# A change to a kernel

A Trainium2 kernel in raw Bass. Each change is traced through the code before it is run; then its result is given, and at the end why.

## The inputs

From the reference program:

~~~python
kernel_name = 'mk_cond_resid_d4_seqx_r2_3bbf1d'
~~~

The reference program's inputs, by name, type and shape:

~~~text
x: float32 [128, 128, 2048]
cond_128: float32 [128, 128]
fside_S_0: float32 [128]
L0_cond_weight: float32 [128, 32, 9]
L0_cond_c_weight: float32 [128, 128]
L1_cond_W0: float32 [128, 128]
L1_cond_b0: float32 [128]
L1_cond_W1: float32 [128, 128]
L1_cond_b1: float32 [128]
L1_cond_W2: float32 [128, 8]
L1_cond_b2: float32 [8]
L1_cond_weight: float32 [8, 128, 128, 1]
L1_cond_bias_k: float32 [8, 128]
L2_cond_weight: float32 [128, 32, 9]
L2_cond_c_weight: float32 [128, 128]
L3_cond_W0: float32 [128, 128]
L3_cond_b0: float32 [128]
L3_cond_W1: float32 [128, 128]
L3_cond_b1: float32 [128]
L3_cond_W2: float32 [128, 8]
L3_cond_b2: float32 [8]
L3_cond_weight: float32 [8, 128, 128, 1]
L3_cond_bias_k: float32 [8, 128]
~~~

## The kernel

This version passes the check below. Parts that the changes do not touch are left out, as marked.

~~~python
from contextlib import ExitStack
import concourse.bass as bass
from concourse import mybir
F32 = mybir.dt.float32
ALU = mybir.AluOpType
ACT = mybir.ActivationFunctionType
AX = mybir.AxisListType
P = 128
GROUPS = 4
CG = P // GROUPS
PH = 4
PAR = 2
BLOCK = PH * PAR
BANK = 512
PB = 2
PRODUCTS = 4
SPREAD = 4
WARMING = 8
EYE_ROW = 1
ONLY_EVEN, BOTH, SIGNED, ONLY_ODD = range(PRODUCTS)
PROD_ORDER = (BOTH, SIGNED, ONLY_EVEN, ONLY_ODD)
A, B_HALF = 0, 1
LOWER, UPPER = slice(0, P // 2), slice(P // 2, P)
LEADING, TRAILING = (0, 1), (2, 3)
CONV_SIGNALS = 8
COPIES = 3
def conditioned_layers(nc, x, wide, bias_k, b2, experts, expert_rows, conv_w, out):
    B, C, L = x.shape
    PAIRS = B // PB
    EXPERTS = bias_k.shape[0]
    R = L // BLOCK
    ROW = R + 1
    XROW = L + BLOCK
    T = PB * ROW
    HALF = PH * T + 1
    SLICE = P * P // PH
    SETS = SLICE // BANK
    LEAD = 2
    assert C == P and B == P and PB * R == BANK and PAR * R == BANK and PAIRS > 4
    mix_dram = [nc.dram_tensor(f"mix_dram{m}", (B, P * P), F32).ap() for m in range(2)]
    with ExitStack() as ctx:
        def sb(name, shape, dtype=F32):
            return ctx.enter_context(nc.sbuf_tensor(name, shape, dtype))
        def sem(name):
            return ctx.enter_context(nc.semaphore(name))
# ... lines 46 to 51 left out
        outb = sb("outb", [P, PB, L])
        mixw = [sb(f"mixw{m}", [P, PB, GROUPS, P]) for m in range(2)]
        prod_w = [sb(f"prod_w{v}", [P, PRODUCTS, PH, P]) for v in range(2)]
        bias_table = sb("bias_table", [P, B + 2 * LEAD * PB, 2])
        bias_now = sb("bias_now", [P, (LEAD + 1) * PB, 2])
# ... lines 57 to 64 left out
        psum = ctx.enter_context(nc.psum_tensor("psum", [P, 2, 4, BANK], F32))
        rows = [diff2[:].rearrange("p n c -> p (n c)")[:, 0:SLICE], outb[:].rearrange("p b l -> p (b l)")]
        staging = y[1][:].rearrange("p j g b r -> p j (g b r)").rearrange("p j (r c) -> p j r c", r=PH)
        early = y[0][:].rearrange("p j g b r -> p (j g b r)").rearrange("p (n c) -> p n c", n=4)
        expert_sb = [early[:, m].rearrange("p (k o) -> p k o", k=EXPERTS) for m in range(2)]
        weighted = [early[:, 2 + m].rearrange("p (k o) -> p k o", k=EXPERTS) for m in range(2)]
        centre_taps = [mixw[v][:].rearrange("p b g o -> p (b g o)")[:, 0:BANK].rearrange("p (s c) -> p s c", s=PH)
                       for v in range(2)]
        homes = [shared[1][:, 0], shared[1][:, 1], early[:, 0:2].rearrange("p n c -> p (n c)"),
                 early[:, 2:4].rearrange("p n c -> p (n c)"), staging[:, 0], staging[:, 1],
                 shared[0][:, 0], shared[0][:, 1], rows[0][:, 0:PH * BANK], rows[0][:, PH * BANK:],
                 outb[:, 0, :], outb[:, 1, :]]
        homes = [h if len(h.shape) == 3 else h.rearrange("p (r c) -> p r c", r=PH) for h in homes]
        AHEAD = 14
        home_of = list(range(10)) + [0, 1, 4, 5, 10, 11]
        LAST_IN_SHARED, LAST_IN_Y, LAST_IN_DIFF = ((6, 7), (10, 11)), ((2, 3), (12, 13)), (8, 9)
        ATT_BANK = ((A, 0), (A, 1))
        wide_at = [0]
        def field(cols):
            wide_at[0] += cols
            return wide_sb[:, wide_at[0] - cols:wide_at[0]]
        emb_sb, eye_sb, small_eye, fside_sb = field(B), field(P), field(CG), field(1)
        ctx_sb = [field(P) for _ in range(2)]
        par = [{"w0": field(P), "w1": field(P), "w2": field(EXPERTS), "b0": field(1), "b1": field(1)}
# ... lines 89 to 112 left out
        bias_pe = sem("bias_pe")
        bias_ready = sem("bias_ready")
        agg_pe = sem("agg_pe")
        agg_taken = {"act": sem("agg_taken_act"), "dve": sem("agg_taken_dve")}
        agg_stored = [sem(f"agg_stored{j}") for j in range(2 * SETS)]
        picked = sem("picked")
        x_loaded = sem("x_loaded")
        diff_ready = [sem(f"diff_ready{v}") for v in range(2)]
        conv_done = [sem(f"conv_done{v}") for v in range(2)]
        shared_ready = [sem(f"shared_ready{v}") for v in range(2)]
        sums_taken = [sem(f"sums_taken{v}") for v in range(2)]
        y_ready = [sem(f"y_ready{v}") for v in range(2)]
        mix_loaded = [sem(f"mix_loaded{m}") for m in range(2)]
        mix_done = [sem(f"mix_done{m}") for m in range(2)]
        x2_ready = sem("x2_ready")
        x2_upper = sem("x2_upper")
        out_upper = sem("out_upper")
        agg_part = sem("agg_part")
        sums_part = sem("sums_part")
        y_part = sem("y_part")
        out_ready = sem("out_ready")
        out_stored = [sem(f"out_stored{b}") for b in range(PB)]
        SMALL_LOADS = 16 * 2
        MIX_LOADS = 16 * PH
        def half_of(j):
            return A if j == 1 else j % 2
        HALVED = (2, 3, 4, 5, 6)
        def taken(j):
            return agg_taken["act"], j + 1
        def upper_taken(j):
            return agg_taken["dve"], HALVED.index(j) + 1
        def same_home_before(j):
            return max(k for k in range(j) if home_of[k] == home_of[j])
        def load_x_on(queue, n):
            for b in range(PB):
                queue.dma_start(xin[:, b * XROW + PH:b * XROW + PH + L], x[PB * n + b]).then_inc(x_loaded, 16)
        def load_mix_on(queue, m, n, home=None):
            home = m if home is None else home
            src = mix_dram[m].rearrange("b (g i o) -> i b g o", g=GROUPS, i=CG)
            for r in range(PH):
                queue.dma_start(mixw[home][CG * r:CG * (r + 1)], src[:, bass.ds(PB * n, PB)]
                                ).then_inc(mix_loaded[home], 16)
        def whole(i):
            return isinstance(i, int)
        def pipeline(eng, step):
            step(0)
            step(1)
            with nc.Fori(2, PAIRS - 2, engines=[eng.engine], hint_back_edge=True) as i:
                step(i)
            for i in range(PAIRS - 2, PAIRS + 2):
                step(i)
        def has_front(i):
            return not (whole(i) and i >= PAIRS)
        def has_middle(i):
            return not (whole(i) and not 1 <= i <= PAIRS)
        def has_back(i):
            return not (whole(i) and i < 2)
        def has_next(i):
            return not (whole(i) and i + 1 >= PAIRS)
        def diff_of(v, kind):
            if v == 0:
                return diff0[:, PROD_ORDER.index(kind)]
            return {BOTH: diff2[:, 0], SIGNED: diff2[:, 1], ONLY_EVEN: diff0[:, 0], ONLY_ODD: diff0[:, 1]}[kind]
        def x2_of(b, phases):
            into = x2[:].rearrange("p (j c) -> p j c", j=PAR)[:, :, 0:PH * T]
            into = into.rearrange("p j (r b m) -> p j r b m", r=PH, b=PB)[:, :, phases, b, 0:R]
            return into, psum[:, b, :, :].rearrange("p r (j m) -> p j r m", j=PAR)[:, :, phases]
        def out_of(b, phases):
            return (outb[:, b, :].rearrange("p (m j r) -> p m j r", j=PAR, r=PH)[:, :, :, phases],
                    psum[:, b, :, :].rearrange("p r (j m) -> p m j r", j=PAR)[:, :, :, phases])
        block = ctx.enter_context(nc.Block())
        @block.sync
        def _(sp):
            def load_taps(v):
                for d, into in enumerate((prod_w[v][:, ONLY_EVEN], centre_taps[v], prod_w[v][:, ONLY_ODD])):
                    sp.dma_start(into, conv_w[v][:, d]).then_inc(taps_loaded[v], 16)
            def load_rows(m):
                sp.wait_ge(rows_clear[m], 1)
                for at, given in ((slice(0, P, SPREAD), slice(0, P // SPREAD)),
                                  (slice(EYE_ROW, P, CG), slice(P // SPREAD, P // SPREAD + PH))):
                    into = rows[m][at, :].rearrange("q (n c) -> q n c", n=SETS)
                    sp.dma_start(into, expert_rows[m][:, given].rearrange("n q c -> q n c")
                                 ).then_inc(rows_loaded[m], 16)
            def columns_of(m, j):
                return mix_dram[m].rearrange("b (r c) -> b r c", r=PH)[:, :, j * BANK:(j + 1) * BANK]
            sp.wait_ge(par_loaded, 16)
            load_rows(0)
            load_taps(0)
            load_x_on(sp, 0)
            load_rows(1)
            def store_agg(j):
                m, part = divmod(j, SETS)
                sp.wait_ge(*taken(j))
                if j in HALVED:
                    sp.wait_ge(*upper_taken(j))
                if j == AHEAD:
                    sp.wait_ge(agg_part, 1)
                sp.dma_start(columns_of(m, part), homes[home_of[j]]).then_inc(agg_stored[j], 16)
            for j in range(SETS):
                store_agg(j)
# ... lines 213 to 215 left out
                sp.wait_ge(agg_stored[j], 16)
            load_mix_on(sp, 0, 0)
            sp.wait_ge(diff_ready[0], PRODUCTS)
            load_x_on(sp, 1)
            for j in range(SETS, AHEAD):
                store_agg(j)
            def step(i):
                if whole(i) and i == 0:
                    for j in range(AHEAD, 2 * SETS):
                        store_agg(j)
                if whole(i) and i == 1:
                    for j in range(SETS, 2 * SETS):
                        sp.wait_ge(agg_stored[j], 16)
                    sp.wait_ge(taps_ready, 2)
                    load_mix_on(sp, 1, 0)
                if whole(i) and i == PAIRS:
                    sp.wait_ge(mix_done[0], PB * PAIRS)
                    load_mix_on(sp, 1, PAIRS - 1, home=0)
                if has_back(i):
                    for b in range(PB):
                        if whole(i) and i == PAIRS + 1 and b == PB - 1:
                            sp.wait_ge(out_ready, PB * PAIRS)
                            sp.wait_ge(out_upper, 1)
                            sp.dma_start(out[B - 1, :, L // 2:L], outb[:, b, L // 2:L]).then_inc(out_stored[b], 16)
                            continue
                        sp.wait_ge(out_ready, PB * (i - 2) + b + 1)
                        sp.dma_start(out[PB * (i - 2) + b], outb[:, b, :]).then_inc(out_stored[b], 16)
                    if has_front(i):
                        sp.wait_ge(mix_done[1], PB * (i - 1))
                        load_mix_on(sp, 1, i - 1)
                if not (whole(i) and i + 2 >= PAIRS):
                    sp.wait_ge(diff_ready[0], PRODUCTS * (i + 2))
                    load_x_on(sp, i + 2)
                if has_next(i):
                    sp.wait_ge(mix_done[0], PB * (i + 1))
                    load_mix_on(sp, 0, i + 1)
            pipeline(sp, step)
            for b in range(PB):
                sp.wait_ge(out_stored[b], 16 * (PAIRS + b))
        @block.gpsimd
        def _(pool):
            pool.memset(rows[1], 0.0).then_inc(rows_clear[1], 1)
            for b in range(PB):
                pool.memset(xin[:, b * XROW:b * XROW + PH], 0.0)
                e = pool.memset(xin[:, b * XROW + PH + L:(b + 1) * XROW], 0.0)
            e.then_inc(edges_clear, 1)
            pool.memset(x2[:], 0.0).then_inc(x2_clear, 1)
            pool.wait_ge(par_loaded, 16)
            step = [0]
            def done(ins):
                step[0] += 1
                ins.then_inc(taps_step, 1)
                pool.wait_ge(taps_step, step[0])
            for v in range(2):
                middle = centre_taps[v]
                w = prod_w[v]
                pool.wait_ge(taps_loaded[v], 16 * 3)
                if v == 1:
                    pool.wait_ge(diff_ready[0], PRODUCTS)
                for s in range(PH):
                    centre = middle[:, s, CG * s:CG * (s + 1)]
                    pool.tensor_tensor(centre, centre, small_eye, ALU.add)
                done(pool.tensor_tensor(w[:, SIGNED], w[:, ONLY_EVEN], w[:, ONLY_ODD], ALU.add))
                pool.tensor_scalar(middle, middle, 0.5, None, ALU.mult)
                done(pool.tensor_scalar(w[:, SIGNED], w[:, SIGNED], 0.5, None, ALU.mult))
                done(pool.tensor_tensor(w[:, BOTH], w[:, SIGNED], middle, ALU.add))
                pool.tensor_tensor(w[:, SIGNED], middle, w[:, SIGNED], ALU.subtract).then_inc(taps_ready, 1)
        @block.tensor
        def _(pe):
# ... lines 285 to 303 left out
            def bias_through_experts(m):
                pe.wait_ge(experts_loaded[m], 16)
                for n in range(2):
                    mm = pe.matmul(psum[:, B_HALF, 2 * m + n, :], hid[m]["beta"][:],
                                   expert_sb[m][:, PH * n:PH * (n + 1), :], start=True, stop=True)
                mm.then_inc(through_pe, 1)
            bias_through_experts(0)
            for m in range(2):
                pe.wait_ge(att_ready, 1 + m)
                half, bank = ATT_BANK[m]
                for r in range(PH):
                    mm = pe.matmul(psum[CG * r:CG * (r + 1), half, bank, 0:B],
                                   hid[m]["att"][:].rearrange("b k f -> b (k f)"), eye_sb,
                                   start=True, stop=True)
                mm.then_inc(mlp_pe, 1)
            def finish_bias(m):
                pe.wait_ge(blended, m + 1)
                into = psum[:, B_HALF, 2 * m, 0:B]
                pe.matmul(into, hid[m]["h"][:], eye_sb, start=True, stop=False)
                pe.matmul(into, eye_sb, hid[m]["beta"][:], start=False, stop=False)
                pe.matmul(into, bias_k_sb[:, m, :], hid[m]["att_t"][0:CG, :], start=False, stop=True
                          ).then_inc(bias_pe, 1)
            def aggregate(m, j, half):
                for r in range(PH):
                    mm = pe.matmul(psum[:, half, r, :], hid[m]["att_t"][CG * r:CG * (r + 1), :],
                                   rows[m][CG * r:CG * (r + 1), j * BANK:(j + 1) * BANK],
                                   start=True, stop=True)
                mm.then_inc(agg_pe, 1)
            pe.wait_ge(att_t_ready, 2)
            pe.wait_ge(rows_loaded[0], 16 * 2)
# ... lines 334 to 350 left out
            def nothing():
                pass
            def conv_tile(v, kind, half, s, g, cols, start=False, stop=False):
                at = slice(CG * g, CG * (g + 1))
                moving = diff_of(v, kind).rearrange("p (s b m) -> p s b m", s=PH, b=PB)[at, s, :, 0:R]
                return pe.matmul(psum[cols, half, g, :], prod_w[v][at, kind, s, cols], moving,
                                 start=start, stop=stop, skip_group_check=True)
            def wide_set(v, kind, half, s, groups, start=False, stop=False):
                for g in groups:
                    for cols in (LOWER, UPPER):
                        mm = conv_tile(v, kind, half, s, g, cols, start, stop)
                return mm
            def divided_set(v, s, groups, halves):
                for g in groups:
                    mm = conv_tile(v, ONLY_EVEN, halves[0], s, g, LOWER, stop=s == 1)
                    other = conv_tile(v, ONLY_ODD, halves[1], s + 2, g, UPPER)
                return mm
            def conv(v, n, a_free, b_free, diffs, late, halves=(A, B_HALF), second=nothing, odd=None):
                A, B_HALF = halves
# ... lines 370 to 379 left out
                wide_set(v, BOTH, A, 1, TRAILING)
                wide_set(v, BOTH, A, 3, LEADING).then_inc(conv_done[v], 1)
                wide_set(v, BOTH, A, 2, TRAILING)
                sem_b, count_b = b_free
                pe.wait_ge(diff_ready[v], diffs[1])
                pe.wait_ge(sem_b, count_b)
                wide_set(v, SIGNED, B_HALF, 0, LEADING, start=True)
                wide_set(v, BOTH, A, 3, TRAILING).then_inc(conv_done[v], 1)
                for s in range(1, PH):
                    mm = wide_set(v, SIGNED, B_HALF, s, LEADING)
                    if s == PH - 1:
                        mm.then_inc(conv_done[v], 1)
                    wide_set(v, SIGNED, B_HALF, s - 1, TRAILING, start=s == 1)
                pe.wait_ge(diff_ready[v], diffs[2])
                pe.wait_ge(shared_ready[v], COPIES * n + 1)
                wide_set(v, ONLY_EVEN, A, 3, LEADING)
                wide_set(v, SIGNED, B_HALF, 3, TRAILING).then_inc(conv_done[v], 1)
                wide_set(v, ONLY_EVEN, A, 2, LEADING)
                wide_set(v, ONLY_EVEN, A, 3, TRAILING)
                pe.wait_ge(shared_ready[v], COPIES * n + 2)
                if odd is not None:
                    pe.wait_ge(diff_ready[v], odd)
                divided_set(v, 0, LEADING, halves)
                wide_set(v, ONLY_EVEN, A, 2, TRAILING)
                divided_set(v, 1, LEADING, halves).then_inc(conv_done[v], 1)
                pe.wait_ge(shared_ready[v], COPIES * n + 3)
                divided_set(v, 0, TRAILING, halves)
                wide_set(v, ONLY_ODD, B_HALF, 0, LEADING)
                divided_set(v, 1, TRAILING, halves).then_inc(conv_done[v], 1)
                wide_set(v, ONLY_ODD, B_HALF, 1, LEADING, stop=True).then_inc(conv_done[v], 1)
                wide_set(v, ONLY_ODD, B_HALF, 0, TRAILING)
            def conv_tail(v, half=B_HALF):
                wide_set(v, ONLY_ODD, half, 1, TRAILING, stop=True).then_inc(conv_done[v], 1)
            def mix_set(m, half, b, g, rows_at, home=None):
                home = m if home is None else home
                for r in rows_at:
                    at = slice(CG * r, CG * (r + 1))
                    for cols in (LOWER, UPPER):
                        mm = pe.matmul(psum[cols, half, r, :], mixw[home][at, b, g, cols], y[home][at, :, g, b, :],
                                       start=g == 0, stop=g == GROUPS - 1)
                return mm
            def mix(m, n, a_free, a_free_trailing, b_free, late, parts=False):
                if parts:
                    pe.wait_ge(y_part, 2)
                else:
                    pe.wait_ge(y_ready[m], 2 * n + 2)
                pe.wait_ge(mix_loaded[m], MIX_LOADS * (n + 1))
                pe.wait_ge(*a_free)
                mix_set(m, A, 0, 0, LEADING)
                late()
                mix_set(m, A, 0, 1, LEADING)
                pe.wait_ge(*a_free_trailing)
                mix_set(m, A, 0, 0, TRAILING)
                if parts:
                    pe.wait_ge(y_ready[m], 2)
                for g in range(2, GROUPS):
                    mix_set(m, A, 0, g, LEADING)
                    mix_set(m, A, 0, g - 1, TRAILING)
                pe.wait_ge(*b_free)
                mix_set(m, B_HALF, 1, 0, LEADING)
                mix_set(m, A, 0, GROUPS - 1, TRAILING).then_inc(mix_done[m], 1)
                for g in range(1, GROUPS):
                    mix_set(m, B_HALF, 1, g, LEADING)
                    mix_set(m, B_HALF, 1, g - 1, TRAILING)
            def half_mix(b, home, late, second=nothing):
                mix_set(1, b, b, 0, LEADING, home)
                late()
                mix_set(1, b, b, 1, LEADING, home)
                second()
                mix_set(1, b, b, 0, TRAILING, home)
                for g in range(2, GROUPS):
                    mix_set(1, b, b, g, LEADING, home)
                    mix_set(1, b, b, g - 1, TRAILING, home)
            def half_mix_tail(b, home):
                mix_set(1, b, b, GROUPS - 1, TRAILING, home).then_inc(mix_done[1], 1)
            def mix_tail(m):
                mix_set(m, B_HALF, 1, GROUPS - 1, TRAILING).then_inc(mix_done[m], 1)
            def front(i):
                if whole(i) and i == 0:
                    conv(0, 0, taken(AHEAD - 2), taken(AHEAD - 1), (1, 2, 4), nothing)
                else:
                    conv(0, i, (x2_ready, PB * (i - 1) + 1), (x2_ready, PB * (i - 1) + 2),
                         (PRODUCTS * i + (1 if whole(i) and i == 1 else 3),
                          PRODUCTS * i + (2 if whole(i) and i == 1 else 4),
                          PRODUCTS * i + (3 if whole(i) and i == 1 else 4)), lambda: mix_tail(0),
                         odd=PRODUCTS * i + 4 if whole(i) and i == 1 else None)
            def last(i):
                n = i - 2
                if has_front(i):
                    mix(1, n, (sums_taken[0], COPIES * i + 1), (sums_taken[0], COPIES * i + 2),
                        (sums_taken[0], COPIES * i + 3), lambda: conv_tail(0))
            def last_two():
                n = PAIRS - 1
                pe.wait_ge(y_ready[1], 2 * n)
                pe.wait_ge(mix_loaded[1], MIX_LOADS * n)
                pe.wait_ge(x2_ready, PB * PAIRS - 1)
                half_mix(0, 1, lambda: mix_tail(0))
                pe.wait_ge(x2_upper, 1)
                conv(1, n, (x2_ready, PB * PAIRS), (out_ready, PB * (n - 1) + 1),
                     (PRODUCTS * n + 1, PRODUCTS * n + 3, PRODUCTS * n + 4), lambda: half_mix_tail(0, 1),
                     halves=(B_HALF, A), odd=PRODUCTS * n + 5, second=lambda: pe.wait_ge(diff_ready[1], PRODUCTS * n + 2))
                pe.wait_ge(sums_taken[1], COPIES * n + 1)
                half_mix(1, 1, lambda: conv_tail(1, A), lambda: pe.wait_ge(sums_taken[1], COPIES * n + 2))
                pe.wait_ge(y_ready[1], 2 * n + 3)
                pe.wait_ge(mix_loaded[0], MIX_LOADS * (PAIRS + 1))
                half_mix(0, 0, lambda: half_mix_tail(1, 1), lambda: pe.wait_ge(y_ready[1], 2 * n + 4))
                pe.wait_ge(out_ready, PB * n)
                half_mix(1, 0, lambda: half_mix_tail(0, 0))
                half_mix_tail(1, 0)
            def middle(i):
                n = i - 1
                diffs = (PRODUCTS * n + 1, PRODUCTS * n + 2, PRODUCTS * n + 4)
                if has_back(i):
                    conv(1, n, (out_ready, PB * (i - 2) + 1), (out_ready, PB * (i - 2) + 2), diffs,
                         lambda: mix_tail(1))
                else:
                    conv(1, n, (sums_taken[0], COPIES * i + 2), (sums_taken[0], COPIES * i + 3), diffs,
                         lambda: conv_tail(0))
            def first_mix(i):
                if whole(i) and i == 0:
                    mix(0, 0, (agg_part, 1), taken(AHEAD), taken(AHEAD + 1), nothing, parts=True)
                else:
                    mix(0, i, (sums_taken[1], COPIES * (i - 1) + 1), (sums_taken[1], COPIES * (i - 1) + 2),
                        (sums_taken[1], COPIES * (i - 1) + 3), lambda: conv_tail(1))
            def step(i):
                if has_front(i):
                    front(i)
                if whole(i) and i == 0:
                    conv_tail(0)
                    for j in range(AHEAD, 2 * SETS):
                        pe.wait_ge(sums_taken[0], 2 + j - AHEAD)
                        aggregate(j // SETS, j % SETS, half_of(j))
                if whole(i) and i >= PAIRS:
                    if i == PAIRS:
                        last_two()
                    return
                if has_back(i):
                    last(i)
                if has_middle(i):
                    middle(i)
                if has_front(i):
                    first_mix(i)
            pipeline(pe, step)
        @block.scalar
        def _(act):
# ... lines 525 to 531 left out
            act.wait_ge(par_loaded, 16)
            for layer, (bias, hout) in enumerate((("b0", "h"), ("b1", "h1"))):
                for m in range(2):
                    act.wait_ge(mlp_pe, 2 * layer + m + 1)
                    nc.scalar.activation(hid[m][hout][:], psum[:, A, m, 0:B], ACT.Gelu,
                                         bias=par[m][bias]).then_inc(mlp_act, 1)
            for m in range(2):
                act.wait_ge(max_ready, 1 + m)
                nc.scalar.activation(hid[m]["exp"][:], psum[:, A, 2 + m, 0:EXPERTS], ACT.Exp, bias=hid[m]["nmax"][:],
                                     accum_out=hid[m]["sum"][:]).then_inc(mlp_act, 1)
            def take_agg(j):
                act.wait_ge(agg_pe, j + 1)
                if 10 <= j < AHEAD:
                    act.wait_ge(agg_stored[same_home_before(j)], 16)
                if j == AHEAD:
                    nc.scalar.copy(homes[home_of[j]][:, 0:2], psum[:, half_of(j), 0:2, :]).then_inc(agg_part, 1)
                    nc.scalar.copy(homes[home_of[j]][:, 2:4], psum[:, half_of(j), 2:4, :]).then_inc(agg_taken["act"], 1)
                    return
                rows_here = slice(0, PH // 2 if j in HALVED else PH)
                nc.scalar.copy(homes[home_of[j]][:, rows_here], psum[:, half_of(j), rows_here, :]
                               ).then_inc(agg_taken["act"], 1)
            for j in range(AHEAD):
                take_agg(j)
            def take_sums(v, n, halves=(A, B_HALF), home=None):
                A, B_HALF = halves
                home = v if home is None else home
                done = CONV_SIGNALS * n
                if not (whole(n) and n == 0):
                    act.wait_ge(y_ready[v], 2 * n)
                else:
                    act.wait_ge(agg_stored[LAST_IN_SHARED[v][0]], 16)
                act.wait_ge(conv_done[v], done + 2)
                nc.scalar.copy(shared[v][:, 0], psum[:, A, :, :]).then_inc(shared_ready[v], 1)
                into = y[home][:].rearrange("p j g b m -> p j g (b m)")
                if whole(n) and n == 0:
                    act.wait_ge(agg_stored[LAST_IN_SHARED[v][1]], 16)
                act.wait_ge(conv_done[v], done + 3)
                nc.scalar.copy(shared[v][:, 1, 0:2], psum[:, B_HALF, 0:2, :]).then_inc(shared_ready[v], 1)
                act.wait_ge(conv_done[v], done + 4)
                nc.scalar.copy(shared[v][:, 1, 2:4], psum[:, B_HALF, 2:4, :]).then_inc(shared_ready[v], 1)
                if whole(n) and n == 0:
                    for j in LAST_IN_Y[v]:
                        act.wait_ge(agg_stored[j], 16)
                act.wait_ge(conv_done[v], done + 5)
                nc.scalar.copy(into[:, 0, 0:2], psum[:, A, 0:2, :]).then_inc(sums_taken[v], 1)
                act.wait_ge(conv_done[v], done + 6)
                nc.scalar.copy(into[:, 0, 2:4], psum[:, A, 2:4, :]).then_inc(sums_taken[v], 1)
                if whole(n) and v == 1 and n == PAIRS - 1:
                    act.wait_ge(conv_done[v], done + 7)
                    nc.scalar.copy(into[:, 1, 0:2], psum[:, B_HALF, 0:2, :]).then_inc(sums_taken[v], 1)
                    act.wait_ge(conv_done[v], done + 8)
                    nc.scalar.copy(into[:, 1, 2:4], psum[:, B_HALF, 2:4, :]).then_inc(sums_taken[v], 1)
                    return
                if whole(n) and v == 0 and n == 0:
                    act.wait_ge(conv_done[v], 7)
                    nc.scalar.copy(into[:, 1, 0:2], psum[:, B_HALF, 0:2, :]).then_inc(sums_part, 1)
                    act.wait_ge(conv_done[v], 8)
                    nc.scalar.copy(into[:, 1, 2:4], psum[:, B_HALF, 2:4, :]).then_inc(sums_taken[v], 1)
                    return
                act.wait_ge(conv_done[v], done + 8)
                nc.scalar.copy(into[:, 1], psum[:, B_HALF, :, :]).then_inc(sums_taken[v], 1)
            def give_out(i, b, phases=slice(0, PH)):
                n = i - 2
                act.wait_ge(mix_done[1], PB * n + b + 1)
                if not (whole(i) and i == 2):
                    act.wait_ge(out_stored[b], 16 * n)
                nc.scalar.activation(*out_of(b, phases), ACT.Identity, bias=bias_now[:, b, 1:2]).then_inc(out_ready, 1)
            def step(i):
                if not (whole(i) and i == 0):
                    if has_middle(i):
                        act.wait_ge(x2_ready, PB * i)
                        if whole(i) and i == PAIRS:
                            act.wait_ge(x2_upper, 1)
                    else:
                        act.wait_ge(out_ready, PB * (i - 2))
                act.wait_ge(bias_ready, 2)
                nc.scalar.copy(bias_now[:], bias_table[:, bass.ds(PB * i, (LEAD + 1) * PB), :]).then_inc(picked, 1)
                act.wait_ge(picked, i + 1)
                if has_front(i):
                    take_sums(0, i)
                if whole(i) and i == 0:
                    for j in range(AHEAD, 2 * SETS):
                        take_agg(j)
                if whole(i) and i >= PAIRS:
                    give_out(i, 0)
                    if i == PAIRS:
                        take_sums(1, PAIRS - 1, halves=(B_HALF, A), home=0)
                        give_out(i, 1)
                    else:
                        give_out(i, 1, phases=slice(0, PH // 2))
                        act.wait_ge(out_ready, PB * PAIRS)
                        act.wait_ge(out_upper, 1)
                        act.dma_start(out[B - 1, :, 0:L // 2], outb[:, 1, 0:L // 2]).then_inc(out_stored[1], 16)
                    return
                if has_back(i):
                    for b in range(PB):
                        give_out(i, b)
                if has_middle(i):
                    take_sums(1, i - 1)
                if has_front(i):
                    if whole(i) and i == 0:
                        act.wait_ge(x2_clear, 1)
                    for b in range(PB):
                        act.wait_ge(mix_done[0], PB * i + b + 1)
                        phases = slice(0, PH // 2 if whole(i) and i == PAIRS - 1 and b == 1 else PH)
                        nc.scalar.activation(*x2_of(b, phases), ACT.Identity, bias=bias_now[:, 2 * PB + b, 0:1]
                                             ).then_inc(x2_ready, 1)
            pipeline(act, step)
        @block.vector
        def _(dve):
            chain = [0]
            def link(ins):
                chain[0] += 1
                ins.then_inc(dve_step, 1)
                dve.wait_ge(dve_step, chain[0])
            def diff_of_xin(n, kinds):
                dve.wait_ge(x_loaded, 16 * PB * (n + 1))
                eighths = xin[:].rearrange("p (m c) -> p m c", c=BLOCK)
                at = [eighths[:, q // 2:q // 2 + T - 1, PH * (q % 2):PH * (q % 2 + 1)] for q in range(4)]
                make_diffs(0, at, kinds, lambda kind: diff_of(0, kind).rearrange(
                    "p (s c) -> p c s", s=PH)[:, 0:T - 1, :])
            def diff_of_x2(n, kinds):
                dve.wait_ge(x2_ready, PB * (n + 1))
                if whole(n) and n == 0:
                    for j in LAST_IN_DIFF:
                        dve.wait_ge(agg_stored[j], 16)
                size = PH * T - 1
                at = [x2[:, start:start + size] for start in (HALF - 1, 0, HALF, 1)]
                make_diffs(1, at, kinds, lambda kind: diff_of(1, kind)[:, 0:size])
            def make_diffs(v, at, kinds, into):
                for kind in kinds:
                    in0, in1, op = {ONLY_EVEN: (at[0], at[2], ALU.subtract), BOTH: (at[1], at[2], ALU.add),
                                    SIGNED: (at[2], at[1], ALU.subtract), ONLY_ODD: (at[3], at[1], ALU.subtract)}[kind]
                    nc.vector.tensor_tensor(into(kind), in0, in1, op).then_inc(diff_ready[v], 1)
            nc.vector.memset(hid[0]["att_t"][:], 0.0).then_inc(blank, 1)
# ... lines 667 to 675 left out
            for v in range(2):
                dve.wait_ge(ctx_pe, v + 1)
                nc.vector.tensor_scalar(hid[v]["beta"][:], psum[:, A, 2 + v, 0:B], fside_sb, None, ALU.add
                                        ).then_inc(beta_ready, 1)
            for m in range(2):
# ... lines 681 to 683 left out
            for m in range(2):
                h = hid[m]
                dve.wait_ge(mlp_act, 5 + m)
                link(nc.vector.reciprocal(h["inv"][:], h["sum"][:]))
                nc.vector.tensor_scalar(h["att"][:, :, 0], h["exp"][:], h["inv"][:], None, ALU.mult).then_inc(att_ready, 1)
            for m in range(2):
                dve.wait_ge(mlp_pe, 7 + m)
                half, bank = ATT_BANK[m]
                nc.vector.tensor_copy(hid[m]["att_t"][:], psum[:, half, bank, 0:B]).then_inc(att_t_ready, 1)
            for m in range(2):
                dve.wait_ge(through_pe, m + 1)
# ... lines 695 to 708 left out
            diff_of_xin(0, (BOTH, SIGNED, ONLY_EVEN, ONLY_ODD))
            def outputs(v, n, home=None):
                home = v if home is None else home
                flat = y[home][:].rearrange("p j g b m -> p j (g b m)")
                kept = shared[v][:].rearrange("p j g c -> p j (g c)")
                dve.wait_ge(shared_ready[v], COPIES * n + 3)
                if whole(n) and v == 0 and n == 0:
                    lead, trail = slice(0, GROUPS // 2 * BANK), slice(GROUPS // 2 * BANK, GROUPS * BANK)
                    dve.wait_ge(sums_taken[v], 1)
                    nc.vector.tensor_tensor(flat[:, 0, lead], flat[:, 0, lead], kept[:, 1, lead], ALU.subtract
# ... lines 719 to 722 left out
                    dve.wait_ge(sums_part, 1)
                    nc.vector.tensor_tensor(flat[:, 1, lead], flat[:, 1, lead], kept[:, 0, lead], ALU.add
                                            ).then_inc(y_part, 1)
                    dve.wait_ge(sums_taken[v], 3)
                    nc.vector.tensor_tensor(flat[:, 1, trail], flat[:, 1, trail], kept[:, 0, trail], ALU.add
                                            ).then_inc(y_ready[v], 1)
                    return
                if whole(n) and v == 1 and n == PAIRS - 1:
                    mid = GROUPS // 2 * BANK
                    dve.wait_ge(sums_taken[v], COPIES * n + 1)
                    nc.vector.tensor_tensor(flat[:, 0, 0:mid], flat[:, 0, 0:mid], kept[:, 1, 0:mid], ALU.subtract
# ... lines 734 to 737 left out
                    dve.wait_ge(sums_taken[v], COPIES * n + 3)
                    nc.vector.tensor_tensor(flat[:, 1, 0:mid], flat[:, 1, 0:mid], kept[:, 0, 0:mid], ALU.add
                                            ).then_inc(y_ready[v], 1)
                    dve.wait_ge(sums_taken[v], COPIES * n + 4)
                    nc.vector.tensor_tensor(flat[:, 1, mid:], flat[:, 1, mid:], kept[:, 0, mid:], ALU.add
                                            ).then_inc(y_ready[v], 1)
                    return
                dve.wait_ge(sums_taken[v], COPIES * n + 2)
                nc.vector.tensor_tensor(flat[:, 0], flat[:, 0], kept[:, 1], ALU.subtract).then_inc(y_ready[v], 1)
                dve.wait_ge(sums_taken[v], COPIES * n + 3)
                nc.vector.tensor_tensor(flat[:, 1], flat[:, 1], kept[:, 0], ALU.add).then_inc(y_ready[v], 1)
            def last_diffs():
                n = PAIRS - 1
                dve.wait_ge(mix_done[0], PB * PAIRS)
                dve.wait_ge(picked, PAIRS)
                nc.vector.tensor_scalar(*x2_of(1, slice(PH // 2, PH)), bias_now[:, 2 * PB + 1, 0:1], None, ALU.add
                                        ).then_inc(x2_upper, 1)
                dve.wait_ge(x2_ready, PB * PAIRS)
                size, mid = PH * T - 1, PH // 2 * T
                for at in (slice(0, mid), slice(mid, size)):
                    if at.start:
                        dve.wait_ge(x2_upper, 1)
                    nc.vector.tensor_tensor(diff_of(1, BOTH)[:, at], x2[:, at], x2[:, HALF + at.start:HALF + at.stop],
                                            ALU.add).then_inc(diff_ready[1], 1)
                diff_of_x2(n, (SIGNED, ONLY_EVEN, ONLY_ODD))
            def last_out():
                dve.wait_ge(mix_done[1], PB * PAIRS)
                dve.wait_ge(picked, PAIRS + 2)
                dve.wait_ge(out_stored[1], 16 * (PAIRS - 1))
                nc.vector.tensor_scalar(*out_of(1, slice(PH // 2, PH)), bias_now[:, 1, 1:2], None, ALU.add
                                        ).then_inc(out_upper, 1)
            def step(i):
                if whole(i) and i == PAIRS:
                    last_diffs()
                elif has_middle(i):
                    diff_of_x2(i - 1, (BOTH, SIGNED))
                    if has_front(i):
                        dve.wait_ge(conv_done[0], CONV_SIGNALS * i + 2)
                    diff_of_x2(i - 1, (ONLY_EVEN,))
                    if has_front(i):
                        dve.wait_ge(conv_done[0], CONV_SIGNALS * i + 4)
                    diff_of_x2(i - 1, (ONLY_ODD,))
                if has_front(i):
                    outputs(0, i)
                if whole(i) and i == 0:
                    dve.wait_ge(conv_done[0], CONV_SIGNALS)
                    diff_of_xin(1, (BOTH, SIGNED, ONLY_EVEN, ONLY_ODD))
                elif has_next(i):
                    dve.wait_ge(conv_done[0], CONV_SIGNALS * i + 8)
                    diff_of_xin(i + 1, (ONLY_EVEN, ONLY_ODD))
                    if has_middle(i):
                        dve.wait_ge(conv_done[1], CONV_SIGNALS * (i - 1) + 6)
                    diff_of_xin(i + 1, (BOTH,))
                    if has_middle(i):
                        dve.wait_ge(conv_done[1], CONV_SIGNALS * i)
                    diff_of_xin(i + 1, (SIGNED,))
                if has_middle(i):
                    outputs(1, i - 1, 0 if whole(i) and i == PAIRS else 1)
                if whole(i) and i == PAIRS + 1:
                    last_out()
            pipeline(dve, step)
def kernel(x, cond_128, fside_S_0, L0_cond_weight, L0_cond_c_weight, L1_cond_W0, L1_cond_b0, L1_cond_W1, L1_cond_b1,
# ... lines 800 to 806 left out
    def give(name, a):
        a = np.ascontiguousarray(a)
        arrays[name] = a
        return nc.dram_tensor(name, a.shape, mybir.dt.from_np(a.dtype), kind="ExternalInput").ap()
    def blocks(w):
        w = np.asarray(w)
        o, c, k = w.shape
# ... lines 814 to 823 left out
    def expert_rows(w, eye):
        w = np.asarray(w)[..., 0].transpose(0, 2, 1)
        w = w.reshape(w.shape[0], 4, 8, -1).transpose(2, 1, 0, 3).reshape(8, 4 * w.shape[0], -1)
        return np.concatenate([w, eye.reshape(4, 8, -1).transpose(1, 0, 2)], axis=1)
    def expert_matrices(w):
        return np.asarray(w)[..., 0].transpose(2, 0, 1)
    def col(a):
        return np.asarray(a).reshape(-1, 1)
# ... lines 832 to 839 left out
    args = {
# ... lines 841 to 849 left out
        "out": nc.dram_tensor("out", x.shape, F32, kind="ExternalOutput").ap(),
# ... lines 851 to 855 left out
~~~

## The check

Each version is built for the chip and then run in the instruction-level simulator with its race detector on. The run must end, and the outputs must be finite and agree with the reference within bounds. A version can fail by a data race, a semaphore race, a deadlock, NaN or inf, wrong values, a read of memory that it has not written, or a refusal by the build. The simulator fills memory that was never written with NaN and refuses most reads of bytes that still belong to an earlier tile.

## Change 1, to the kernel above

~~~diff
--- before.py
+++ after.py
@@ -131,6 +131,8 @@
         sums_part = sem("sums_part")
         y_part = sem("y_part")
         out_ready = sem("out_ready")
+        first_half_mixed = sem("first_half_mixed")
+        out_first_half = sem("out_first_half")
         out_stored = [sem(f"out_stored{b}") for b in range(PB)]
         SMALL_LOADS = 16 * 2
         MIX_LOADS = 16 * PH
@@ -177,9 +179,10 @@
             into = x2[:].rearrange("p (j c) -> p j c", j=PAR)[:, :, 0:PH * T]
             into = into.rearrange("p j (r b m) -> p j r b m", r=PH, b=PB)[:, :, phases, b, 0:R]
             return into, psum[:, b, :, :].rearrange("p r (j m) -> p j r m", j=PAR)[:, :, phases]
-        def out_of(b, phases):
-            return (outb[:, b, :].rearrange("p (m j r) -> p m j r", j=PAR, r=PH)[:, :, :, phases],
-                    psum[:, b, :, :].rearrange("p r (j m) -> p m j r", j=PAR)[:, :, :, phases])
+        def out_of(b, phases, blocks=slice(0, R), half=None):
+            return (outb[:, b, :].rearrange("p (m j r) -> p m j r", j=PAR, r=PH)[:, blocks, :, phases],
+                    psum[:, b if half is None else half, :, :].rearrange("p r (j m) -> p m j r", j=PAR)[:, blocks, :, phases])
+        in_halves = slice(0, R // 2), slice(R // 2, R)
         block = ctx.enter_context(nc.Block())
         @block.sync
         def _(sp):
@@ -234,11 +237,17 @@
                 if has_back(i):
                     for b in range(PB):
                         if whole(i) and i == PAIRS + 1 and b == PB - 1:
+                            sp.wait_ge(out_first_half, 1)
+                            sp.wait_ge(out_upper, 2)
+                            sp.dma_start(out[B - 1, :, 0:L // 2], outb[:, b, 0:L // 2]).then_inc(out_stored[b], 16)
                             sp.wait_ge(out_ready, PB * PAIRS)
-                            sp.wait_ge(out_upper, 1)
-                            sp.dma_start(out[B - 1, :, L // 2:L], outb[:, b, L // 2:L]).then_inc(out_stored[b], 16)
+                            sp.wait_ge(out_upper, 3)
+                            late = slice(L - L // 4, L)
+                            sp.dma_start(out[B - 1, :, late], outb[:, b, late]).then_inc(out_stored[b], 16)
                             continue
                         sp.wait_ge(out_ready, PB * (i - 2) + b + 1)
+                        if whole(i) and i == PAIRS + 1:
+                            sp.wait_ge(out_upper, 1)
                         sp.dma_start(out[PB * (i - 2) + b], outb[:, b, :]).then_inc(out_stored[b], 16)
                     if has_front(i):
                         sp.wait_ge(mix_done[1], PB * (i - 1))
@@ -251,7 +260,7 @@
                     load_mix_on(sp, 0, i + 1)
             pipeline(sp, step)
             for b in range(PB):
-                sp.wait_ge(out_stored[b], 16 * (PAIRS + b))
+                sp.wait_ge(out_stored[b], 16 * (PAIRS + 2 * b))
         @block.gpsimd
         def _(pool):
             pool.memset(rows[1], 0.0).then_inc(rows_clear[1], 1)
@@ -452,6 +461,29 @@
                     mix_set(1, b, b, g - 1, TRAILING, home)
             def half_mix_tail(b, home):
                 mix_set(1, b, b, GROUPS - 1, TRAILING, home).then_inc(mix_done[1], 1)
+            def mix_in_halves(late):
+                def part(half, g, rows_at, blocks):
+                    for r in rows_at:
+                        at = slice(CG * r, CG * (r + 1))
+                        for cols in (LOWER, UPPER):
+                            mm = pe.matmul(psum[cols, half, r, :].rearrange("p (j m) -> p j m", j=PAR)[:, :, blocks],
+                                           mixw[0][at, 1, g, cols], y[0][at, :, g, 1, blocks],
+                                           start=g == 0, stop=g == GROUPS - 1)
+                    return mm
+                early, end = in_halves
+                part(B_HALF, 0, LEADING, early)
+                late()
+                for g in range(1, GROUPS):
+                    part(B_HALF, g, LEADING, early)
+                    part(B_HALF, g - 1, TRAILING, early)
+                pe.wait_ge(out_ready, PB * PAIRS - 1)
+                pe.wait_ge(out_upper, 1)
+                part(A, 0, LEADING, end)
+                part(B_HALF, GROUPS - 1, TRAILING, early).then_inc(first_half_mixed, 1)
+                for g in range(1, GROUPS):
+                    part(A, g, LEADING, end)
+                    part(A, g - 1, TRAILING, end)
+                part(A, GROUPS - 1, TRAILING, end).then_inc(mix_done[1], 1)
             def mix_tail(m):
                 mix_set(m, B_HALF, 1, GROUPS - 1, TRAILING).then_inc(mix_done[m], 1)
             def front(i):
@@ -484,8 +516,7 @@
                 pe.wait_ge(mix_loaded[0], MIX_LOADS * (PAIRS + 1))
                 half_mix(0, 0, lambda: half_mix_tail(1, 1), lambda: pe.wait_ge(y_ready[1], 2 * n + 4))
                 pe.wait_ge(out_ready, PB * n)
-                half_mix(1, 0, lambda: half_mix_tail(0, 0))
-                half_mix_tail(1, 0)
+                mix_in_halves(lambda: half_mix_tail(0, 0))
             def middle(i):
                 n = i - 1
                 diffs = (PRODUCTS * n + 1, PRODUCTS * n + 2, PRODUCTS * n + 4)
@@ -613,15 +644,23 @@
                     for j in range(AHEAD, 2 * SETS):
                         take_agg(j)
                 if whole(i) and i >= PAIRS:
-                    give_out(i, 0)
                     if i == PAIRS:
+                        give_out(i, 0)
                         take_sums(1, PAIRS - 1, halves=(B_HALF, A), home=0)
                         give_out(i, 1)
                     else:
-                        give_out(i, 1, phases=slice(0, PH // 2))
+                        give_out(i, 0, phases=slice(0, PH // 2))
+                        act.wait_ge(first_half_mixed, 1)
+                        act.wait_ge(out_stored[1], 16 * (PAIRS - 1))
+                        nc.scalar.activation(*out_of(1, slice(0, PH // 2), in_halves[0]), ACT.Identity,
+                                             bias=bias_now[:, 1, 1:2]).then_inc(out_first_half, 1)
+                        act.wait_ge(mix_done[1], PB * PAIRS)
+                        nc.scalar.activation(*out_of(1, slice(0, PH // 2), in_halves[1], half=A), ACT.Identity,
+                                             bias=bias_now[:, 1, 1:2]).then_inc(out_ready, 1)
                         act.wait_ge(out_ready, PB * PAIRS)
-                        act.wait_ge(out_upper, 1)
-                        act.dma_start(out[B - 1, :, 0:L // 2], outb[:, 1, 0:L // 2]).then_inc(out_stored[1], 16)
+                        act.wait_ge(out_upper, 3)
+                        late = slice(L // 2, L - L // 4)
+                        act.dma_start(out[B - 1, :, late], outb[:, 1, late]).then_inc(out_stored[1], 16)
                     return
                 if has_back(i):
                     for b in range(PB):
@@ -761,11 +800,17 @@
                                             ALU.add).then_inc(diff_ready[1], 1)
                 diff_of_x2(n, (SIGNED, ONLY_EVEN, ONLY_ODD))
             def last_out():
-                dve.wait_ge(mix_done[1], PB * PAIRS)
+                upper = slice(PH // 2, PH)
                 dve.wait_ge(picked, PAIRS + 2)
+                dve.wait_ge(mix_done[1], PB * PAIRS - 1)
+                dve.wait_ge(out_stored[0], 16 * (PAIRS - 1))
+                nc.vector.tensor_scalar(*out_of(0, upper), bias_now[:, 0, 1:2], None, ALU.add).then_inc(out_upper, 1)
                 dve.wait_ge(out_stored[1], 16 * (PAIRS - 1))
-                nc.vector.tensor_scalar(*out_of(1, slice(PH // 2, PH)), bias_now[:, 1, 1:2], None, ALU.add
-                                        ).then_inc(out_upper, 1)
+                for blocks, half, (signal, value) in zip(in_halves, (B_HALF, A), ((first_half_mixed, 1),
+                                                                                 (mix_done[1], PB * PAIRS))):
+                    dve.wait_ge(signal, value)
+                    nc.vector.tensor_scalar(*out_of(1, upper, blocks, half), bias_now[:, 1, 1:2], None, ALU.add
+                                            ).then_inc(out_upper, 1)
             def step(i):
                 if whole(i) and i == PAIRS:
                     last_diffs()
~~~

### Trace

1. Hunks in order.
 - Two new semaphores, `first_half_mixed` and `out_first_half`.
 - `out_of` gains `blocks` and `half`; `in_halves` splits the R blocks.
 - sync, step PAIRS+1: b=0 also waits `out_upper` 1. b=1 becomes two stores (first half, last quarter).
 - The final `out_stored` wait becomes 16*(PAIRS+2b).
 - tensor: `mix_in_halves` replaces the last `half_mix(1, 0)` and its tail. It uses all four banks of B_HALF, then all four of A.
 - scalar, step PAIRS+1: b=0 lower phases only, b=1 in two activations, a third store.
 - vector: `last_out` makes three tensor_scalars, each incrementing `out_upper`.

2. Sizes. B=128 gives PAIRS=64. `PB * R == BANK` gives R=256, so L=2048. `in_halves` is 0:128 and 128:256. SETS=8. The last pair is n=63, handled at i=65 by ACT, DVE and SP, and in `last_two` on PE.

3. Shapes of the new matmuls. The output is `psum[cols, half, r, :]` viewed as (j=2, m=256) and cut to 2x128, on 64 partitions. The moving operand is `y[0][at, :, g, 1, blocks]`, 32 rows by 2x128, and the weights are 32x64. Counts match: 256 fp32 columns inside one 2 KiB bank. Row tile r writes bank r only, so different row tiles never share a bank, which the Trainium skill's PSUM page requires. The names `early`, `end` and `late` are local and nothing else in the function needs the outer `early`.

4. Accumulation. Do start flags clear a live group? For B_HALF the order is g0 LEADING, then (g1 L, g0 T), (g2 L, g1 T), (g3 L, g2 T), then g3 T after `part(A, 0, LEADING, end)`. Each bank receives g0..g3 once with start only at g0, and each bank holds one column half. The A start lands in a different bank from any open B_HALF group. The late `half_mix_tail(0, 0)` finishes A banks 2,3 for b=0 before any `part(A, ...)`. Unwritten columns of the banks are not read: `out_of` takes the same `blocks`. The sums are complete.

5. Is B_HALF free at the first part? Its last reader is `give_out(64, 1)`, which raises `out_ready` to 126. PE waits `out_ready, PB * n` = 126. That read is closed.

6. Is A free at `part(A, 0, LEADING, end)`? Output b=0 of pair 63 is now read by two engines: ACT phases 0,1 (banks 0,1), raising `out_ready` to 127, and DVE `out_of(0, upper)` (banks 2,3), raising `out_upper` to 1. PE executes `pe.wait_ge(out_ready, PB * PAIRS - 1)` = 127 and `pe.wait_ge(out_upper, 1)`. Both readers are covered. The two readers use separate banks, so they do not collide with each other.

7. Who produces A for b=0? `half_mix_tail(1, 1)` brings `mix_done[1]` to 126 and `half_mix_tail(0, 0)` to 127. ACT in `give_out(65, 0)` waits PB*63+1=127, and DVE waits PB*PAIRS-1=127. PE issues that tail before its own wait for 127 on `out_ready`, so the circle has an entry point. The remaining needs are `out_stored[0]` at 16*63, met by SP's store of pair 62 in step 64, and `picked` 66. ACT's copy at i=65 raises `picked` to 66 after waiting `out_ready` 126, before any new PE wait matters. No cycle appears.

8. b=1, first half. `first_half_mixed` sits on the last B_HALF matmul, and the skill's tensor page says matmuls complete in program order, so all four B_HALF banks are finished. ACT waits it and reads B_HALF banks 0,1; DVE waits it and reads banks 2,3. PE at that time writes only A. No instruction writes B_HALF afterwards.

9. b=1, second half. The final matmul raises `mix_done[1]` to 128. ACT waits 128 before reading A banks 0,1; DVE's second zip entry waits 128 before A banks 2,3. `half=A` is 0, but the test is `half is None`, so 0 is kept and A is selected. In both functions A is the module constant, since only `conv` and `take_sums` rebind it. Correct half.

10. Writes to outb. A block is 8 elements, m*8+j*4+r. Blocks 0:128 fill 0:1024, the rest 1024:2048. ACT writes r 0,1 and DVE r 2,3, disjoint bytes. Is the old content stored first? For b=0, ACT waits `out_stored[0]` 16*63 inside `give_out`, and DVE waits the same. For b=1, both wait `out_stored[1]` 16*63 before their first write.

11. Reads of outb by DMA. b=0: SP waits `out_ready` 127 and `out_upper` 1. First half of b=1: `out_first_half` 1 and `out_upper` 2, covering ACT's and DVE's writes of 0:1024; later writes go to 1024 and up. Then SP stores 1536:2048 and ACT 1024:1536, each after `out_ready` 128 and `out_upper` 3. The ranges 0:1024, 1024:1536 and 1536:2048 cover the row exactly once.

12. Semaphore counts. `out_stored[1]` gets 63 stores before and 3 at the end: 66*16, and the final wait is 16*(64+2)=16*66. `out_stored[0]` gets 64. Can the new stores satisfy the 16*63 wait early? They are issued only after `out_upper` 2 and `out_first_half` 1, both signalled after ACT and DVE passed that wait. The three final stores may overlap on one semaphore, yet only their full total is waited for. `out_upper` is raised only by DVE, in queue order; `out_ready` only by ACT. The dropped wait of ACT for b=1 inside `give_out` is replaced by explicit ones with the same values.

13. Bias. Is `bias_now[:, 0, 1:2]` the right entry for DVE? `give_out(65, 0)` uses the same column in the same step, after `picked` 66. No later copy overwrites it, because i=65 is the last step. The value is right.

14. Operands. PE output is fp32 PSUM. DVE takes one PSUM tensor and one SBUF pointer scalar. The output views keep partition plus three free dims, as the skill's 4-D layout permits. y[0] is fully ready: `y_ready[1]` 2n+4 was waited in the preceding `half_mix(0, 0)`, and `mix_loaded[0]` just before it. Some semaphore declarations are left out, so the total cannot be formed; two more is small.

15. Weighing: no fault was found in data, counts or ordering. The riskiest new access is PE overwriting A for the second half while b=0 is being read by ACT and DVE; it is closed by `pe.wait_ge(out_ready, PB * PAIRS - 1)` with `pe.wait_ge(out_upper, 1)`. The forecast is that the version passes.

Verdict before the run: it passes the check (chance of passing: 92 in 100).

### Result

The version passed the check. It also gave the right result on a Trainium2 chip.

## Why change 1 passed

A near version failed with a data race:

~~~text
PsumBankConflict: PSUM bank conflict (core 0): Activation READ(psum) and the earlier PE WRITE(psum) both use PSUM bank 4, partitions 0-31, and nothing orders them: the earlier instruction is PE instruction #22649 and engine Activation is only synchronized with PE instructions through #22632.
Prior Instruction I-2430 :  PE Matmult out=[dt.float32@psum_set+2176:[[4096, 64], [256, 2], [1, 128]]] in=[dt.float32@y0_set+1920:[[4096, 32], [2048, 2], [1, 128]], dt.float32@mixw0_set+896:[[1024, 32], [1, 64]]] start_tensor_calc=False stop_tensor_calc=True tile_size=(32, 64) tile_position=(0, 0) 
[cut]
~~~

From that version to this one (the hunks that bear on the fault; 2 others are left out):

~~~diff
--- before.py
+++ after.py
@@ -180,7 +180,7 @@
             into = into.rearrange("p j (r b m) -> p j r b m", r=PH, b=PB)[:, :, phases, b, 0:R]
             return into, psum[:, b, :, :].rearrange("p r (j m) -> p j r m", j=PAR)[:, :, phases]
-        def out_of(b, phases, blocks=slice(0, R)):
+        def out_of(b, phases, blocks=slice(0, R), half=None):
             return (outb[:, b, :].rearrange("p (m j r) -> p m j r", j=PAR, r=PH)[:, blocks, :, phases],
-                    psum[:, b, :, :].rearrange("p r (j m) -> p m j r", j=PAR)[:, blocks, :, phases])
+                    psum[:, b if half is None else half, :, :].rearrange("p r (j m) -> p m j r", j=PAR)[:, blocks, :, phases])
         in_halves = slice(0, R // 2), slice(R // 2, R)
         block = ctx.enter_context(nc.Block())
@@ -461,24 +463,26 @@
                 mix_set(1, b, b, GROUPS - 1, TRAILING, home).then_inc(mix_done[1], 1)
             def mix_in_halves(late):
-                def part(g, rows_at, blocks):
+                def part(half, g, rows_at, blocks):
                     for r in rows_at:
                         at = slice(CG * r, CG * (r + 1))
                         for cols in (LOWER, UPPER):
-                            mm = pe.matmul(psum[cols, 1, r, :].rearrange("p (j m) -> p j m", j=PAR)[:, :, blocks],
+                            mm = pe.matmul(psum[cols, half, r, :].rearrange("p (j m) -> p j m", j=PAR)[:, :, blocks],
                                            mixw[0][at, 1, g, cols], y[0][at, :, g, 1, blocks],
                                            start=g == 0, stop=g == GROUPS - 1)
                     return mm
                 early, end = in_halves
-                part(0, LEADING, early)
+                part(B_HALF, 0, LEADING, early)
                 late()
                 for g in range(1, GROUPS):
-                    part(g, LEADING, early)
-                    part(g - 1, TRAILING, early)
-                part(0, LEADING, end)
-                part(GROUPS - 1, TRAILING, early).then_inc(first_half_mixed, 1)
+                    part(B_HALF, g, LEADING, early)
+                    part(B_HALF, g - 1, TRAILING, early)
+                pe.wait_ge(out_ready, PB * PAIRS - 1)
+                pe.wait_ge(out_upper, 1)
+                part(A, 0, LEADING, end)
+                part(B_HALF, GROUPS - 1, TRAILING, early).then_inc(first_half_mixed, 1)
                 for g in range(1, GROUPS):
-                    part(g, LEADING, end)
-                    part(g - 1, TRAILING, end)
-                part(GROUPS - 1, TRAILING, end).then_inc(mix_done[1], 1)
+                    part(A, g, LEADING, end)
+                    part(A, g - 1, TRAILING, end)
+                part(A, GROUPS - 1, TRAILING, end).then_inc(mix_done[1], 1)
             def mix_tail(m):
                 mix_set(m, B_HALF, 1, GROUPS - 1, TRAILING).then_inc(mix_done[m], 1)
@@ -651,8 +656,8 @@
                                              bias=bias_now[:, 1, 1:2]).then_inc(out_first_half, 1)
                         act.wait_ge(mix_done[1], PB * PAIRS)
-                        nc.scalar.activation(*out_of(1, slice(0, PH // 2), in_halves[1]), ACT.Identity,
+                        nc.scalar.activation(*out_of(1, slice(0, PH // 2), in_halves[1], half=A), ACT.Identity,
                                              bias=bias_now[:, 1, 1:2]).then_inc(out_ready, 1)
                         act.wait_ge(out_ready, PB * PAIRS)
-                        act.wait_ge(out_upper, 2)
+                        act.wait_ge(out_upper, 3)
                         late = slice(L // 2, L - L // 4)
                         act.dma_start(out[B - 1, :, late], outb[:, 1, late]).then_inc(out_stored[1], 16)
@@ -796,9 +801,14 @@
                 diff_of_x2(n, (SIGNED, ONLY_EVEN, ONLY_ODD))
             def last_out():
+                upper = slice(PH // 2, PH)
                 dve.wait_ge(picked, PAIRS + 2)
+                dve.wait_ge(mix_done[1], PB * PAIRS - 1)
+                dve.wait_ge(out_stored[0], 16 * (PAIRS - 1))
+                nc.vector.tensor_scalar(*out_of(0, upper), bias_now[:, 0, 1:2], None, ALU.add).then_inc(out_upper, 1)
                 dve.wait_ge(out_stored[1], 16 * (PAIRS - 1))
-                for blocks, (signal, value) in zip(in_halves, ((first_half_mixed, 1), (mix_done[1], PB * PAIRS))):
+                for blocks, half, (signal, value) in zip(in_halves, (B_HALF, A), ((first_half_mixed, 1),
+                                                                                 (mix_done[1], PB * PAIRS))):
                     dve.wait_ge(signal, value)
-                    nc.vector.tensor_scalar(*out_of(1, slice(PH // 2, PH), blocks), bias_now[:, 1, 1:2], None, ALU.add
+                    nc.vector.tensor_scalar(*out_of(1, upper, blocks, half), bias_now[:, 1, 1:2], None, ALU.add
                                             ).then_inc(out_upper, 1)
             def step(i):
~~~

The tightest place is the end of the kernel. The first half of the last output row is read out while PE computes the second half. The chip rule, from the Trainium skill's PSUM page and enforced by the message, is that two engines may not touch one bank and quadrant at once, even in different columns.

This version puts the halves in different banks: `part(B_HALF, ...)` for `early`, `part(A, 0, LEADING, end)` for the rest. A is still being read for b=0, so PE first passes `pe.wait_ge(out_ready, PB * PAIRS - 1)`, which is 127, and `pe.wait_ge(out_upper, 1)`. The readers follow with `half=A`.

The near version wrote both halves to `psum[cols, 1, r, :]`. Its message names a PE write at psum+2176, which is 2048+128: bank 4, columns of `end`. The operands y0+1920 (1536+256+128) and mixw0+896 (512+384) give g=3, b=1, row tile 0. ACT is ordered with PE only through #22632, likely the `first_half_mixed` matmul, while the write is #22649. The ACT instruction is cut from the message; likely it is the first-half activation reading bank 4.

The trace in hindsight. The forecast was right. Step 8 decided it: after `first_half_mixed` PE writes only A, so the readers of B_HALF meet no PE write. Step 6 closes the other side with the waits for 127 and for `out_upper` 1, and step 9 confirms that `half=A` selects half 0. Recounted: 66 increments of 16 on `out_stored[1]`, 64 on `out_stored[0]`, three on `out_upper`. The passing run settles the open points of steps 7 and 14, circular waits and semaphore space. Step 14 could not form the semaphore total because declarations are left out, and called two more small. That part was a guess.

To carry over. When a change lets one engine read part of a PSUM result while PE still computes the rest, check banks and quadrants rather than columns. If the rest moves to another bank, check that PE waits for every engine still reading that bank.
